# A change to a kernel

A Trainium2 kernel in Tile for eight cores. Each change is traced through the code before it is run; then its result is given, and at the end why.

## The inputs

From the reference program:

~~~python
kernel_name = 'mk_sandwich_d1_jaxref_r8_ac9704'
~~~

The reference program's inputs, by name, type and shape, before any split over the cores:

~~~text
L0_attn_x: bfloat16 [16, 512, 128]
L0_attn_Wq: bfloat16 [128, 512]
L0_attn_Wk: bfloat16 [128, 512]
L0_attn_Wv: bfloat16 [128, 512]
L0_attn_Wo: bfloat16 [512, 128]
L0_ffn_w1_w: bfloat16 [512, 128]
L0_ffn_w1_s: bfloat16 [512]
L0_ffn_w2_w: bfloat16 [512, 128]
L0_ffn_w2_s: bfloat16 [512]
L0_ffn_h1_w: bfloat16 [512, 512]
L0_ffn_h1_s: bfloat16 [512]
L0_ffn_h2_w: bfloat16 [512, 512]
L0_ffn_h2_s: bfloat16 [512]
L0_ffn_w3_w: bfloat16 [128, 512]
L0_ffn_w3_s: bfloat16 [128]
~~~

## The kernel

This version passes the check below.

~~~python
import numpy as np
import ml_dtypes
import concourse.bass as bass
import concourse.tile as tile
from concourse import mybir
BF = mybir.dt.bfloat16
F = mybir.dt.float32
AF = mybir.ActivationFunctionType
OP = mybir.AluOpType
GAMMA = 0.99
EPS = 1e-5
ACT_P = (
    (("As", 0), ("Ms", 0), ("A2", 0)),
    (("As", 0), ("Ms", 0), ("A2", 0), ("Ms", 1)),
)
NB = 2
T = 512
def input_shard_spec():
    return {"L0_attn_x": (("core_a", "core_b", "hbm"), None, None)}
def _tables():
    p = np.arange(128)
    j = np.arange(4)
    eps2 = EPS * GAMMA ** (-2.0 * (4 * p[:, None] + j[None, :]))
    ginv = GAMMA ** (-1.0 * (p[:, None] + 128 * j[None, :]))
    gt = np.broadcast_to(GAMMA ** np.arange(T)[None, :], (128, T))
    return np.ascontiguousarray(np.concatenate([eps2, ginv, gt], axis=1).astype(np.float32))
def kernel(tc, ins, outs):
    nc = tc.nc
    out = outs[0]
    x = ins["L0_attn_x"]
    tab_d = nc.inline_tensor(_tables(), name="ktab")
    from contextlib import ExitStack
    with ExitStack() as es:
        cp = es.enter_context(tc.sbuf_pool(name="const", bufs=1))
        wp = es.enter_context(tc.sbuf_pool(name="work", bufs=2))
        pp = es.enter_context(tc.psum_pool(name="pp", bufs=2))
        def sc_pair():
            return pp.tile([128, 1024], F, name="sc")
        def gn_bank(dt=F):
            return pp.tile([128, 512 if dt == F else 1024], dt, name="gn" if dt == F else "gnb", tag="gn", bufs=4)
        xn = cp.tile([128, NB, 4, 128], BF, name="xn")
        tab = cp.tile([128, 8 + T], F, name="tab")
        wqkv = cp.tile([128, 3, 512], BF, name="wqkv")
        Wo = cp.tile([128, 4, 128], BF, name="Wo")
        nc.sync.dma_start(out=xn[:, 0], in_=x[0].rearrange("(p j) d -> p j d", j=4))
        nc.scalar.dma_start(out=wqkv[:, 0], in_=ins["L0_attn_Wq"][:, :])
        nc.sync.dma_start(out=wqkv[:, 1], in_=ins["L0_attn_Wk"][:, :])
        nc.sync.dma_start(out=wqkv[:, 2], in_=ins["L0_attn_Wv"][:, :])
        nc.sync.dma_start(out=tab[:], in_=tab_d[:])
        nc.sync.dma_start(out=xn[:, 1], in_=x[1].rearrange("(p j) d -> p j d", j=4))
        raw = {}
        raw_h = cp.tile([128, 2, 4, 512], BF, name="raw_h", tag="every0")
        for n, ko, ki in (("w1", 4, 1), ("w2", 4, 1), ("h1", 4, 4), ("h2", 4, 4), ("w3", 1, 4)):
            w = raw_h[:, int(n[1]) - 1] if n in ("h1", "h2") else cp.tile([128, ko, ki * 128], BF, name="raw_" + n)[:]
            nc.sync.dma_start(out=w, in_=ins[f"L0_ffn_{n}_w"].rearrange("(k p) i -> p k i", p=128))
            sv = cp.tile([128, ko], BF, name="s_" + n)
            nc.sync.dma_start(out=sv[:], in_=ins[f"L0_ffn_{n}_s"].rearrange("(k p) -> p k", p=128))
            raw[n] = (w, sv, ko, ki)
        nc.sync.dma_start(out=Wo[:], in_=ins["L0_attn_Wo"].rearrange("(g p) d -> p g d", p=128))
        eps2 = tab[:, 0:4]
        ginv = tab[:, 4:8]
        gt = tab[:, 8:8 + T]
        eps1 = cp.tile([128, 4], F, name="eps1")
        nc.vector.memset(eps1[:], EPS)
        mhalf = cp.tile([128, 4], F, name="mhalf")
        nc.vector.memset(mhalf[:], -0.5)
        warm = cp.tile([128, 4], F, name="warm")
        nc.gpsimd.tensor_tensor(warm[:], eps1[:], mhalf[:], op=OP.pow)
        ident = cp.tile([128, 128], BF, name="ident")
        m_le = cp.tile([128, 128], BF, name="m_le")
        m_lt = cp.tile([128, 128], BF, name="m_lt")
        m_bd = cp.tile([128, 128], BF, name="m_bd")
        for m in (ident, m_le, m_lt, m_bd):
            nc.vector.memset(m[:], 1.0)
        tri = dict(pattern=[[1, 128]], fill=0.0, base=0, channel_multiplier=-1)
        nc.gpsimd.affine_select(ident[:], ident[:], compare_op=OP.is_equal, **tri)
        nc.gpsimd.affine_select(m_le[:], m_le[:], compare_op=OP.is_ge, **tri)
        nc.gpsimd.affine_select(m_lt[:], m_lt[:], compare_op=OP.is_gt, **tri)
        bd3 = m_bd[:].rearrange("p (b r) -> p b r", r=32)
        nc.gpsimd.affine_select(bd3, bd3, pattern=[[-32, 4], [0, 32]], compare_op=OP.is_ge, fill=0.0, base=0, channel_multiplier=1)
        nc.gpsimd.affine_select(bd3, bd3, pattern=[[32, 4], [0, 32]], compare_op=OP.is_ge, fill=0.0, base=31, channel_multiplier=-1)
        wT = {}
        def prep_scale(n, k0, k1):
            w, sv, ko, ki = raw[n]
            for k in range(k0, k1):
                if ki * ko > 4:
                    nc.vector.tensor_scalar(w[:, k], w[:, k], sv[:, k:k + 1], None, op0=OP.mult)
                else:
                    nc.gpsimd.tensor_tensor(w[:, k], w[:, k], sv[:, k:k + 1].broadcast_to([128, ki * 128]), op=OP.mult)
        def prep_tr(n, i0, per, eng):
            w, sv, ko, ki = raw[n]
            if n not in wT:
                wT[n] = cp.tile([128, ki, ko * 128], BF, name="T_" + n)
            ps = gn_bank(BF)
            for i in range(i0, i0 + per):
                for k in range(ko):
                    c = ((i - i0) * ko + k) * 128
                    nc.tensor.transpose(ps[:, c:c + 128], w[:, k, i * 128:(i + 1) * 128], ident[:])
            dst = wT[n][:, i0:i0 + per].rearrange("p a b -> p (a b)")
            if eng:
                nc.vector.tensor_copy(dst, ps[:, 0:512])
            else:
                nc.scalar.copy(dst, ps[:, 0:512])
        def all_prep():
            prep_scale("w1", 0, 4)
            prep_scale("w2", 0, 4)
            yield
            prep_tr("w1", 0, 1, 1)
            prep_scale("w3", 0, 1)
            yield
            prep_tr("w2", 0, 1, 0)
            prep_scale("h1", 0, 2)
            yield
            prep_tr("w3", 0, 4, 1)
            prep_scale("h1", 2, 4)
            yield
            for i in range(4):
                prep_tr("h1", i, 1, i % 2)
                prep_scale("h2", i, i + 1)
                yield
            for i in range(4):
                prep_tr("h2", i, 1, i % 2)
                yield
        def rstd_of(mv, eps_ap, name):
            r = wp.tile([128, 4], F, name=name)
            ea = eps1[:] if eps_ap is None else eps_ap
            nc.gpsimd.tensor_tensor(r[:], mv[:, :, 1], ea, op=OP.add)
            nc.gpsimd.tensor_tensor(r[:], r[:], mhalf[:], op=OP.pow)
            return r
        def stats(src4, name):
            st = wp.tile([128, 4, 6], F, name=name + "_st")
            mv = wp.tile([128, 4, 2], F, name=name + "_mv")
            for j in range(4):
                nc.vector.bn_stats(st[:, j], src4[:, j])
                nc.vector.bn_aggr(mv[:, j], st[:, j])
            return mv
        def norm_steps(src4, name, dst_view):
            mv = stats(src4, name)
            r = rstd_of(mv, None, name + "_r")
            yield
            xh = wp.tile([128, 4, 128], BF, name=name + "_xh")
            for j in range(4):
                nc.vector.tensor_scalar(xh[:, j], src4[:, j], mv[:, j, 0:1], r[:, j:j + 1], op0=OP.subtract, op1=OP.mult)
            ps = gn_bank(BF)
            for j in range(4):
                nc.tensor.transpose(ps[:, j * 128:(j + 1) * 128], xh[:, j], ident[:])
            yield
            nc.vector.tensor_copy(dst_view, ps[:, 0:512].rearrange("d (j p) -> d j p", j=4))
            yield
        class Unit:
            def __init__(self, b, g, xT, oT):
                self.b, self.g, self.xT, self.oT = b, g, xT, oT
                self.acts = ACT_P[(b * 4 + g) % len(ACT_P)]
            def pT(self):
                gc = slice(self.g * 128, (self.g + 1) * 128)
                out = []
                for w in range(2):
                    ps = gn_bank()
                    nc.tensor.matmul(ps[:], wqkv[:, w, gc], self.xT[:], start=True, stop=True)
                    t = wp.tile([128, T], BF, name="qkT"[w] + "T", bufs=3)
                    nc.scalar.copy(t[:], ps[:])
                    out.append(t)
                self.qT, self.kT = out
            def pN(self):
                gc = slice(self.g * 128, (self.g + 1) * 128)
                gb = ginv.unsqueeze(2).broadcast_to([128, 4, 128])
                out = []
                for w in (1, 2, 0):
                    ps = gn_bank()
                    for i in range(4):
                        nc.tensor.matmul(ps[:, i * 128:(i + 1) * 128], self.xT[:, i * 128:(i + 1) * 128], wqkv[:, w, gc], start=True, stop=True, skip_group_check=True)
                    t = wp.tile([128, 4, 128], BF, name="qkv"[w] + "n", bufs=3)
                    pv = ps[:].rearrange("p (i d) -> p i d", i=4)
                    if w == 2:
                        nc.vector.tensor_tensor(t[:], pv, gb, op=OP.mult)
                    else:
                        nc.scalar.copy(t[:], pv)
                    if w == 1:
                        self.kw = wp.tile([128, 4, 128], BF, name="kw", bufs=3)
                        nc.gpsimd.tensor_tensor(self.kw[:], t[:], gb, op=OP.mult)
                    out.append(t)
                self.kn, self.vn, self.qn = out
            def state(self, lh, rh, name):
                ps = gn_bank()
                for i in range(3):
                    for n in range(i, 3):
                        nc.tensor.matmul(ps[:, n * 128:(n + 1) * 128], lh[:, i], rh[:, i],
                                         start=(i == 0 and n == 0), stop=True, skip_group_check=True)
                t = wp.tile([128, 3, 128], BF, name=name)
                nc.vector.tensor_tensor(t[:], ps[:, 0:384].rearrange("p (n d) -> p n d", n=3),
                                        m_bd[:].unsqueeze(1).broadcast_to([128, 3, 128]), op=OP.mult)
                return t
            def scores(self, lT, rT, strict, nm, bufs):
                t = wp.tile([128, 4, 4, 128], BF, name=nm, bufs=bufs)
                for hp in range(2):
                    ps = sc_pair()
                    for i in range(4):
                        for h in (2 * hp, 2 * hp + 1):
                            c = (h % 2) * 512 + i * 128
                            nc.tensor.matmul(ps[:, c:c + 128],
                                             lT[32 * h:32 * h + 32, i * 128:(i + 1) * 128],
                                             rT[32 * h:32 * h + 32, i * 128:(i + 1) * 128],
                                             start=True, stop=True, skip_group_check=True)
                    bv = ps[:].rearrange("p (s t) -> p s t", t=128)
                    tv = t[:, 2 * hp:2 * hp + 2].rearrange("p h s t -> p (h s) t")
                    if (nm, hp) in self.acts:
                        nc.scalar.copy(tv, bv)
                        nc.gpsimd.affine_select(tv, tv, pattern=[[0, 8], [1, 128]],
                                                compare_op=OP.is_gt if strict else OP.is_ge,
                                                fill=0.0, base=0, channel_multiplier=-1)
                    else:
                        nc.vector.tensor_tensor(tv, bv, (m_lt if strict else m_le)[:].unsqueeze(1).broadcast_to([128, 8, 128]), op=OP.mult)
                return t
            def intra(self, bank, lh, mat):
                for i in range(4):
                    for h in range(4):
                        nc.tensor.matmul(bank[32 * h:32 * h + 32, i * 128:(i + 1) * 128], lh[:, i, h * 32:h * 32 + 32], mat[:, h, i],
                                         start=False, stop=True, skip_group_check=True)
            def inter(self, bank, S, R, first):
                for i in range(1, 4):
                    nc.tensor.matmul(bank[:, i * 128:(i + 1) * 128], S[:, i - 1], R[:, i * 128:(i + 1) * 128],
                                     start=(first and i == 1), stop=True, skip_group_check=True)
            def sA(self):
                self.As = self.scores(self.kT, self.qT, False, "As", 3)
            def sM(self):
                self.Ms = self.scores(self.qT, self.kT, True, "Ms", 2)
            def sA2(self):
                self.A2 = self.scores(self.qT, self.wT, False, "A2", 2)
            def sCS(self):
                self.Ss = self.state(self.kn, self.kw, "Ss")
                self.Cs = self.state(self.qn, self.vn, "Cs")
            def sG(self):
                self.Gs = self.state(self.kn, self.Yn, "Gs")
            def sw(self):
                wb = gn_bank()
                self.inter(wb, self.Ss, self.qT, True)
                self.intra(wb, self.kw, self.As)
                self.wT = wp.tile([128, T], BF, name="wT")
                nc.vector.tensor_tensor(self.wT[:], wb[:], gt, op=OP.mult)
            def sY(self):
                yb = gn_bank()
                for i in range(1, 4):
                    nc.tensor.matmul(yb[:, i * 128:(i + 1) * 128], self.kT[:, i * 128:(i + 1) * 128], self.Cs[:, i - 1],
                                     start=(i == 1), stop=True, skip_group_check=True)
                for i in range(4):
                    for h in range(4):
                        nc.tensor.matmul(yb[:, i * 128 + h * 32:i * 128 + h * 32 + 32], self.Ms[:, h, i], self.vn[:, i, h * 32:h * 32 + 32],
                                         start=False, stop=True, skip_group_check=True)
                self.Yn = wp.tile([128, 4, 128], BF, name="Yn")
                nc.scalar.mul(self.Yn[:].rearrange("p i d -> p (i d)"), yb[:], -1.0)
            def so(self):
                bank = gn_bank()
                self.inter(bank, self.Cs, self.wT, True)
                self.inter(bank, self.Gs, self.qT, False)
                self.intra(bank, self.Yn, self.As)
                self.intra(bank, self.vn, self.A2)
                nc.scalar.copy(self.oT[:, self.g], bank[:])
        def post_steps(b, oT, res):
            ps = gn_bank()
            for j in range(4):
                for g in range(4):
                    nc.tensor.matmul(ps[:, j * 128:(j + 1) * 128],
                                     oT[:, g].rearrange("p (t j) -> p j t", j=4)[:, j], Wo[:, g],
                                     start=(g == 0), stop=(g == 3))
            yield
            y4 = ps[:].rearrange("p (j d) -> p j d", j=4)
            mv = stats(y4, "ln2")
            r = rstd_of(mv, eps2, "ln2_r")
            yield
            yl = wp.tile([128, 4, 128], BF, name="yl")
            for j in range(4):
                nc.vector.tensor_scalar(yl[:, j], y4[:, j], mv[:, j, 0:1], r[:, j:j + 1], op0=OP.subtract, op1=OP.mult)
            x2 = wp.tile([128, 4, 128], F, name="x2")
            nc.vector.tensor_tensor(x2[:], yl[:], xn[:, b], op=OP.add)
            x2T = wp.tile([128, T], BF, name="x2T")
            yield
            yield from norm_steps(x2, "ln3", x2T[:].rearrange("d (j p) -> d j p", j=4))
            h0 = wp.tile([128, 4, T], BF, name="h0", bufs=1)
            for k in range(4):
                p1, p2 = gn_bank(), gn_bank()
                for nm, p in (("w1", p1), ("w2", p2)):
                    nc.tensor.matmul(p[:], wT[nm][:, 0, k * 128:(k + 1) * 128], x2T[:], start=True, stop=True)
                g = wp.tile([128, T], BF, name="silu")
                nc.scalar.activation(g[:], p1[:], AF.Silu)
                nc.vector.tensor_tensor(h0[:, k], p2[:], g[:], op=OP.mult)
                yield
            cur = h0
            for n in ("h1", "h2"):
                nx = wp.tile([128, 4, T], BF, name="act_" + n, bufs=1)
                for k in range(4):
                    p = gn_bank()
                    for i in range(4):
                        nc.tensor.matmul(p[:], wT[n][:, i, k * 128:(k + 1) * 128], cur[:, i], start=(i == 0), stop=(i == 3))
                    nc.scalar.activation(nx[:, k], p[:], AF.Gelu)
                    yield
                cur = nx
            ps = gn_bank()
            for j in range(4):
                for i in range(4):
                    nc.tensor.matmul(ps[:, j * 128:(j + 1) * 128], cur[:, i, j * 128:(j + 1) * 128], wT["w3"][:, i],
                                     start=(i == 0), stop=(i == 3))
            y4 = ps[:].rearrange("p (j d) -> p j d", j=4)
            mv = stats(y4, "ln4")
            r = rstd_of(mv, None, "ln4_r")
            yield
            yl = wp.tile([128, 4, 128], BF, name="yl4")
            for j in range(4):
                nc.vector.tensor_scalar(yl[:, j], y4[:, j], mv[:, j, 0:1], r[:, j:j + 1], op0=OP.subtract, op1=OP.mult)
            final = cp.tile([128, 4, 128], BF, name=f"final{b}")
            nc.vector.tensor_tensor(final[:], yl[:], x2[:], op=OP.add)
            res.append(final)
            yield
        every = [cp.tile([128, 8, 512], BF, name=f"every{b}", tag=f"every{b}") for b in range(NB)]
        def send(b, final):
            with tc.collective(replica_groups=[list(range(8))], shared_outs=[every[b][:]], sems=1) as cc:
                (recv,) = cc.sems
                cc.remote_dma_broadcast_einops(every[b][:], final[:].rearrange("p j d -> p (j d)"), remote_sem=recv, repeat="R p f -> S p R f")
                cc.wait_inc(recv, 16, acquire=[every[b][:]])
            ov = out.rearrange("(r b) (p j) d -> p r b (j d)", b=NB, j=4)
            for r in range(0, 8, 4):
                nc.sync.dma_start(out=ov[:, r:r + 4, b], in_=every[b][:, r:r + 4])
        xTs = [wp.tile([128, T], BF, name="xT") for _ in range(NB)]
        oTs = [wp.tile([128, 4, T], BF, name="oT") for _ in range(NB)]
        U = [Unit(b, g, xTs[b], oTs[b]) for b in range(NB) for g in range(4)]
        ln1 = [norm_steps(xn[:, b], "ln1", xTs[b][:].rearrange("d (p j) -> d j p", j=4)) for b in range(NB)]
        done = []
        prep = all_prep()
        post = post_steps(0, oTs[0], done)
        side = [None]
        per = (0, 2, 2, 2, 1, 1, 2, 2)
        def run_side(k):
            for _ in range(k):
                if side[0] is not None and next(side[0], "end") == "end":
                    side[0] = None
        ET = mybir.EngineType
        with tc.manual_schedule(engines={ET.PE, ET.Activation, ET.DVE, ET.Pool}):
            for _ in ln1[0]:
                pass
            U[0].pT()
            U[0].pN()
            next(ln1[1])
            U[0].sA()
            next(ln1[1])
            U[1].pT()
            U[0].sM()
            next(ln1[1])
            U[0].sCS()
            U[1].pN()
            for n in range(8):
                if n == 1:
                    side[0] = prep
                has1, has2 = n + 1 < 8, n + 2 < 8
                if has1:
                    U[n + 1].sA()
                U[n].sw()
                if n > 0:
                    U[n - 1].so()
                if n == 4:
                    side[0] = post
                run_side(per[n])
                if has1:
                    U[n + 1].sM()
                U[n].sY()
                if has1:
                    U[n + 1].sCS()
                run_side(per[n])
                U[n].sA2()
                if has2:
                    U[n + 2].pT()
                U[n].sG()
                if has2:
                    U[n + 2].pN()
                run_side(per[n])
            U[7].so()
            run_side(100)
        send(0, done[0])
        for _ in post_steps(1, oTs[1], done):
            pass
        send(1, done[1])
~~~

## The check

Each version is built for the chip and then run in the instruction-level simulator with its race detector on. The run must end, and the outputs must be finite and agree with the reference within bounds. A version can fail by a data race, a semaphore race, a deadlock, NaN or inf, wrong values, a read of memory that it has not written, or a refusal by the build. The simulator fills memory that was never written with NaN and refuses most reads of bytes that still belong to an earlier tile. Tile gives a tile its slot at its first write; tiles of one tag take their slots in the order in which the code first writes them, while other ready work may be reordered; a deadlock over slots is found when the kernel is built.

## Change 1, to the kernel above

~~~diff
--- before.py
+++ after.py
@@ -20,7 +20,7 @@
 def _tables():
     p = np.arange(128)
     j = np.arange(4)
-    eps2 = EPS * GAMMA ** (-2.0 * (4 * p[:, None] + j[None, :]))
+    eps2 = EPS * GAMMA ** (-2.0 * (2 * p[:, None] + 256 * (j // 2)[None, :] + (j % 2)[None, :]))
     ginv = GAMMA ** (-1.0 * (p[:, None] + 128 * j[None, :]))
     gt = np.broadcast_to(GAMMA ** np.arange(T)[None, :], (128, T))
     return np.ascontiguousarray(np.concatenate([eps2, ginv, gt], axis=1).astype(np.float32))
@@ -38,21 +38,21 @@
             return pp.tile([128, 1024], F, name="sc")
         def gn_bank(dt=F):
             return pp.tile([128, 512 if dt == F else 1024], dt, name="gn" if dt == F else "gnb", tag="gn", bufs=4)
-        xn = cp.tile([128, NB, 4, 128], BF, name="xn")
+        xn = cp.tile([128, NB, 2, 2, 128], BF, name="xn")
         tab = cp.tile([128, 8 + T], F, name="tab")
         wqkv = cp.tile([128, 3, 512], BF, name="wqkv")
         Wo = cp.tile([128, 4, 128], BF, name="Wo")
-        nc.sync.dma_start(out=xn[:, 0], in_=x[0].rearrange("(p j) d -> p j d", j=4))
+        xv = x.rearrange("b (h p j) d -> p b h j d", h=2, j=2)
+        nc.sync.dma_start(out=xn[:, 0], in_=xv[:, 0])
         nc.scalar.dma_start(out=wqkv[:, 0], in_=ins["L0_attn_Wq"][:, :])
         nc.sync.dma_start(out=wqkv[:, 1], in_=ins["L0_attn_Wk"][:, :])
         nc.sync.dma_start(out=wqkv[:, 2], in_=ins["L0_attn_Wv"][:, :])
         nc.sync.dma_start(out=tab[:], in_=tab_d[:])
-        nc.sync.dma_start(out=xn[:, 1], in_=x[1].rearrange("(p j) d -> p j d", j=4))
+        nc.sync.dma_start(out=xn[:, 1], in_=xv[:, 1])
         raw = {}
-        raw_h = cp.tile([128, 2, 4, 512], BF, name="raw_h", tag="every0")
         for n, ko, ki in (("w1", 4, 1), ("w2", 4, 1), ("h1", 4, 4), ("h2", 4, 4), ("w3", 1, 4)):
-            w = raw_h[:, int(n[1]) - 1] if n in ("h1", "h2") else cp.tile([128, ko, ki * 128], BF, name="raw_" + n)[:]
-            nc.sync.dma_start(out=w, in_=ins[f"L0_ffn_{n}_w"].rearrange("(k p) i -> p k i", p=128))
+            w = cp.tile([128, ko, ki * 128], BF, name="raw_" + n)
+            nc.sync.dma_start(out=w[:], in_=ins[f"L0_ffn_{n}_w"].rearrange("(k p) i -> p k i", p=128))
             sv = cp.tile([128, ko], BF, name="s_" + n)
             nc.sync.dma_start(out=sv[:], in_=ins[f"L0_ffn_{n}_s"].rearrange("(k p) -> p k", p=128))
             raw[n] = (w, sv, ko, ki)
@@ -66,6 +66,8 @@
         nc.vector.memset(mhalf[:], -0.5)
         warm = cp.tile([128, 4], F, name="warm")
         nc.gpsimd.tensor_tensor(warm[:], eps1[:], mhalf[:], op=OP.pow)
+        zero = cp.tile([128, 512], BF, name="zero")
+        nc.vector.memset(zero[:], 0.0)
         ident = cp.tile([128, 128], BF, name="ident")
         m_le = cp.tile([128, 128], BF, name="m_le")
         m_lt = cp.tile([128, 128], BF, name="m_lt")
@@ -73,12 +75,14 @@
         for m in (ident, m_le, m_lt, m_bd):
             nc.vector.memset(m[:], 1.0)
         tri = dict(pattern=[[1, 128]], fill=0.0, base=0, channel_multiplier=-1)
-        nc.gpsimd.affine_select(ident[:], ident[:], compare_op=OP.is_equal, **tri)
-        nc.gpsimd.affine_select(m_le[:], m_le[:], compare_op=OP.is_ge, **tri)
-        nc.gpsimd.affine_select(m_lt[:], m_lt[:], compare_op=OP.is_gt, **tri)
         bd3 = m_bd[:].rearrange("p (b r) -> p b r", r=32)
-        nc.gpsimd.affine_select(bd3, bd3, pattern=[[-32, 4], [0, 32]], compare_op=OP.is_ge, fill=0.0, base=0, channel_multiplier=1)
-        nc.gpsimd.affine_select(bd3, bd3, pattern=[[32, 4], [0, 32]], compare_op=OP.is_ge, fill=0.0, base=31, channel_multiplier=-1)
+        def build_ident():
+            nc.gpsimd.affine_select(ident[:], ident[:], compare_op=OP.is_equal, **tri)
+            nc.gpsimd.affine_select(m_le[:], m_le[:], compare_op=OP.is_ge, **tri)
+        def build_masks():
+            nc.gpsimd.affine_select(m_lt[:], m_lt[:], compare_op=OP.is_gt, **tri)
+            nc.gpsimd.affine_select(bd3, bd3, pattern=[[-32, 4], [0, 32]], compare_op=OP.is_ge, fill=0.0, base=0, channel_multiplier=1)
+            nc.gpsimd.affine_select(bd3, bd3, pattern=[[32, 4], [0, 32]], compare_op=OP.is_ge, fill=0.0, base=31, channel_multiplier=-1)
         wT = {}
         def prep_scale(n, k0, k1):
             w, sv, ko, ki = raw[n]
@@ -122,84 +126,101 @@
                 prep_tr("h2", i, 1, i % 2)
                 yield
         def rstd_of(mv, eps_ap, name):
-            r = wp.tile([128, 4], F, name=name)
-            ea = eps1[:] if eps_ap is None else eps_ap
-            nc.gpsimd.tensor_tensor(r[:], mv[:, :, 1], ea, op=OP.add)
-            nc.gpsimd.tensor_tensor(r[:], r[:], mhalf[:], op=OP.pow)
+            r = wp.tile([128, 2], F, name=name)
+            nc.gpsimd.tensor_tensor(r[:], mv[:, :, 1], eps_ap, op=OP.add)
+            nc.gpsimd.tensor_tensor(r[:], r[:], mhalf[:, 0:2], op=OP.pow)
             return r
-        def stats(src4, name):
-            st = wp.tile([128, 4, 6], F, name=name + "_st")
-            mv = wp.tile([128, 4, 2], F, name=name + "_mv")
-            for j in range(4):
-                nc.vector.bn_stats(st[:, j], src4[:, j])
+        def stats(src2, name):
+            st = wp.tile([128, 2, 6], F, name=name + "_st")
+            mv = wp.tile([128, 2, 2], F, name=name + "_mv")
+            for j in range(2):
+                nc.vector.bn_stats(st[:, j], src2[:, j])
+            for j in range(2):
                 nc.vector.bn_aggr(mv[:, j], st[:, j])
             return mv
-        def norm_steps(src4, name, dst_view):
-            mv = stats(src4, name)
-            r = rstd_of(mv, None, name + "_r")
-            yield
-            xh = wp.tile([128, 4, 128], BF, name=name + "_xh")
-            for j in range(4):
-                nc.vector.tensor_scalar(xh[:, j], src4[:, j], mv[:, j, 0:1], r[:, j:j + 1], op0=OP.subtract, op1=OP.mult)
+        def normed(dst, src2, mv, r):
+            for j in range(2):
+                nc.vector.tensor_scalar(dst[:, j], src2[:, j], mv[:, j, 0:1], r[:, j:j + 1], op0=OP.subtract, op1=OP.mult)
+        def norm_steps(src2, name, dst_view, gap):
+            mv = stats(src2, name)
+            r = rstd_of(mv, eps1[:, 0:2], name + "_r")
+            for _ in range(gap):
+                yield
+            xh = wp.tile([128, 2, 128], BF, name=name + "_xh")
+            normed(xh, src2, mv, r)
             ps = gn_bank(BF)
-            for j in range(4):
+            for j in range(2):
                 nc.tensor.transpose(ps[:, j * 128:(j + 1) * 128], xh[:, j], ident[:])
-            yield
-            nc.vector.tensor_copy(dst_view, ps[:, 0:512].rearrange("d (j p) -> d j p", j=4))
-            yield
+            if gap:
+                yield
+            nc.vector.tensor_copy(dst_view, ps[:, 0:256].rearrange("d (j p) -> d j p", j=2))
         class Unit:
-            def __init__(self, b, g, xT, oT):
-                self.b, self.g, self.xT, self.oT = b, g, xT, oT
-                self.acts = ACT_P[(b * 4 + g) % len(ACT_P)]
+            def __init__(self, idx, b, h, gp, xT, oT, prev):
+                self.b, self.h, self.gp, self.oT, self.prev = b, h, gp, oT, prev
+                self.xT = xT[:, 256 * h:256 * h + 256]
+                self.acts = ACT_P[idx % len(ACT_P)]
+                self.gc = [slice((2 * gp + gl) * 128, (2 * gp + gl + 1) * 128) for gl in range(2)]
             def pT(self):
-                gc = slice(self.g * 128, (self.g + 1) * 128)
                 out = []
                 for w in range(2):
                     ps = gn_bank()
-                    nc.tensor.matmul(ps[:], wqkv[:, w, gc], self.xT[:], start=True, stop=True)
-                    t = wp.tile([128, T], BF, name="qkT"[w] + "T", bufs=3)
+                    for gl in range(2):
+                        nc.tensor.matmul(ps[:, gl * 256:(gl + 1) * 256], wqkv[:, w, self.gc[gl]], self.xT, start=True, stop=True, skip_group_check=True)
+                    t = wp.tile([128, 512], BF, name="qk"[w] + "T", bufs=3)
                     nc.scalar.copy(t[:], ps[:])
                     out.append(t)
                 self.qT, self.kT = out
             def pN(self):
-                gc = slice(self.g * 128, (self.g + 1) * 128)
-                gb = ginv.unsqueeze(2).broadcast_to([128, 4, 128])
+                gb = ginv[:, 2 * self.h:2 * self.h + 2].unsqueeze(2).broadcast_to([128, 2, 256])
+                cols = slice(self.gp * 256, self.gp * 256 + 256)
                 out = []
                 for w in (1, 2, 0):
                     ps = gn_bank()
-                    for i in range(4):
-                        nc.tensor.matmul(ps[:, i * 128:(i + 1) * 128], self.xT[:, i * 128:(i + 1) * 128], wqkv[:, w, gc], start=True, stop=True, skip_group_check=True)
-                    t = wp.tile([128, 4, 128], BF, name="qkv"[w] + "n", bufs=3)
-                    pv = ps[:].rearrange("p (i d) -> p i d", i=4)
+                    for i in range(2):
+                        nc.tensor.matmul(ps[:, i * 256:(i + 1) * 256], self.xT[:, i * 128:(i + 1) * 128], wqkv[:, w, cols], start=True, stop=True, skip_group_check=True)
+                    t = wp.tile([128, 2, 256], BF, name="qkv"[w] + "n", bufs=5)
+                    pv = ps[:].rearrange("p (i d) -> p i d", i=2)
                     if w == 2:
                         nc.vector.tensor_tensor(t[:], pv, gb, op=OP.mult)
                     else:
                         nc.scalar.copy(t[:], pv)
                     if w == 1:
-                        self.kw = wp.tile([128, 4, 128], BF, name="kw", bufs=3)
+                        self.kw = wp.tile([128, 2, 256], BF, name="kw", bufs=5)
                         nc.gpsimd.tensor_tensor(self.kw[:], t[:], gb, op=OP.mult)
                     out.append(t)
                 self.kn, self.vn, self.qn = out
-            def state(self, lh, rh, name):
+            def state_a(self, lh, rh, name):
                 ps = gn_bank()
-                for i in range(3):
-                    for n in range(i, 3):
-                        nc.tensor.matmul(ps[:, n * 128:(n + 1) * 128], lh[:, i], rh[:, i],
-                                         start=(i == 0 and n == 0), stop=True, skip_group_check=True)
-                t = wp.tile([128, 3, 128], BF, name=name)
-                nc.vector.tensor_tensor(t[:], ps[:, 0:384].rearrange("p (n d) -> p n d", n=3),
-                                        m_bd[:].unsqueeze(1).broadcast_to([128, 3, 128]), op=OP.mult)
+                t = wp.tile([128, 2, 2, 128], BF, name=name)
+                if self.h == 1:
+                    L, R = getattr(self.prev, lh), getattr(self.prev, rh)
+                    for i in range(2):
+                        for gl in range(2):
+                            c = slice(gl * 128, (gl + 1) * 128)
+                            nc.tensor.matmul(ps[:, c], L[:, i, c], R[:, i, c], start=(i == 0 and gl == 0), stop=True, skip_group_check=True)
+                    self.evac_state(t[:, 0], ps)
+                return ps, t, lh, rh
+            def state_b(self, part):
+                ps, t, lh, rh = part
+                L, R = getattr(self, lh), getattr(self, rh)
+                for gl in range(2):
+                    c = slice(gl * 128, (gl + 1) * 128)
+                    nc.tensor.matmul(ps[:, c], L[:, 0, c], R[:, 0, c], start=(self.h == 0 and gl == 0), stop=True, skip_group_check=True)
+                self.evac_state(t[:, 1], ps)
                 return t
+            def evac_state(self, dst, ps):
+                nc.vector.tensor_tensor(dst, ps[:, 0:256].rearrange("p (g d) -> p g d", g=2),
+                                        m_bd[:].unsqueeze(1).broadcast_to([128, 2, 128]), op=OP.mult)
             def scores(self, lT, rT, strict, nm, bufs):
                 t = wp.tile([128, 4, 4, 128], BF, name=nm, bufs=bufs)
                 for hp in range(2):
                     ps = sc_pair()
-                    for i in range(4):
+                    for s in range(4):
                         for h in (2 * hp, 2 * hp + 1):
-                            c = (h % 2) * 512 + i * 128
+                            c = (h % 2) * 512 + s * 128
                             nc.tensor.matmul(ps[:, c:c + 128],
-                                             lT[32 * h:32 * h + 32, i * 128:(i + 1) * 128],
-                                             rT[32 * h:32 * h + 32, i * 128:(i + 1) * 128],
+                                             lT[32 * h:32 * h + 32, s * 128:(s + 1) * 128],
+                                             rT[32 * h:32 * h + 32, s * 128:(s + 1) * 128],
                                              start=True, stop=True, skip_group_check=True)
                     bv = ps[:].rearrange("p (s t) -> p s t", t=128)
                     tv = t[:, 2 * hp:2 * hp + 2].rearrange("p h s t -> p (h s) t")
@@ -212,168 +233,209 @@
                         nc.vector.tensor_tensor(tv, bv, (m_lt if strict else m_le)[:].unsqueeze(1).broadcast_to([128, 8, 128]), op=OP.mult)
                 return t
             def intra(self, bank, lh, mat):
-                for i in range(4):
+                for s in range(4):
+                    gl, il = s // 2, s % 2
                     for h in range(4):
-                        nc.tensor.matmul(bank[32 * h:32 * h + 32, i * 128:(i + 1) * 128], lh[:, i, h * 32:h * 32 + 32], mat[:, h, i],
+                        c0 = gl * 128 + h * 32
+                        nc.tensor.matmul(bank[32 * h:32 * h + 32, s * 128:(s + 1) * 128], lh[:, il, c0:c0 + 32], mat[:, h, s],
                                          start=False, stop=True, skip_group_check=True)
+            def inter_slots(self):
+                return [(gl, il, slice((2 * gl + il) * 128, (2 * gl + il + 1) * 128)) for il in ((1,) if self.h == 0 else (0, 1)) for gl in range(2)]
             def inter(self, bank, S, R, first):
-                for i in range(1, 4):
-                    nc.tensor.matmul(bank[:, i * 128:(i + 1) * 128], S[:, i - 1], R[:, i * 128:(i + 1) * 128],
-                                     start=(first and i == 1), stop=True, skip_group_check=True)
+                for n, (gl, il, c) in enumerate(self.inter_slots()):
+                    nc.tensor.matmul(bank[:, c], S[:, il, gl], R[:, c], start=(first and n == 0), stop=True, skip_group_check=True)
             def sA(self):
                 self.As = self.scores(self.kT, self.qT, False, "As", 3)
             def sM(self):
                 self.Ms = self.scores(self.qT, self.kT, True, "Ms", 2)
             def sA2(self):
                 self.A2 = self.scores(self.qT, self.wT, False, "A2", 2)
-            def sCS(self):
-                self.Ss = self.state(self.kn, self.kw, "Ss")
-                self.Cs = self.state(self.qn, self.vn, "Cs")
-            def sG(self):
-                self.Gs = self.state(self.kn, self.Yn, "Gs")
-            def sw(self):
-                wb = gn_bank()
-                self.inter(wb, self.Ss, self.qT, True)
-                self.intra(wb, self.kw, self.As)
-                self.wT = wp.tile([128, T], BF, name="wT")
-                nc.vector.tensor_tensor(self.wT[:], wb[:], gt, op=OP.mult)
+            def cs_a(self):
+                self.pS = self.state_a("kn", "kw", "Ss")
+                self.pC = self.state_a("qn", "vn", "Cs")
+            def cs_b(self):
+                self.Ss = self.state_b(self.pS)
+                self.Cs = self.state_b(self.pC)
+            def g_a(self):
+                self.pG = self.state_a("kn", "Yn", "Gs")
+            def g_b(self):
+                self.Gs = self.state_b(self.pG)
+            def w_inter(self):
+                self.wb = gn_bank()
+                self.inter(self.wb, self.Ss, self.qT, True)
+            def w_intra(self):
+                self.intra(self.wb, self.kw, self.As)
+                self.wT = wp.tile([128, 512], BF, name="wT")
+                nc.vector.tensor_tensor(self.wT[:].rearrange("p (g t) -> p g t", g=2), self.wb[:].rearrange("p (g t) -> p g t", g=2),
+                                        gt[:, self.h * 256:self.h * 256 + 256].unsqueeze(1).broadcast_to([128, 2, 256]), op=OP.mult)
             def sY(self):
                 yb = gn_bank()
-                for i in range(1, 4):
-                    nc.tensor.matmul(yb[:, i * 128:(i + 1) * 128], self.kT[:, i * 128:(i + 1) * 128], self.Cs[:, i - 1],
-                                     start=(i == 1), stop=True, skip_group_check=True)
-                for i in range(4):
+                for n, (gl, il, c) in enumerate(self.inter_slots()):
+                    nc.tensor.matmul(yb[:, (il * 2 + gl) * 128:(il * 2 + gl + 1) * 128], self.kT[:, c], self.Cs[:, il, gl],
+                                     start=(n == 0), stop=True, skip_group_check=True)
+                for s in range(4):
+                    gl, il = s // 2, s % 2
                     for h in range(4):
-                        nc.tensor.matmul(yb[:, i * 128 + h * 32:i * 128 + h * 32 + 32], self.Ms[:, h, i], self.vn[:, i, h * 32:h * 32 + 32],
+                        c0 = gl * 128 + h * 32
+                        nc.tensor.matmul(yb[:, il * 256 + c0:il * 256 + c0 + 32], self.Ms[:, h, s], self.vn[:, il, c0:c0 + 32],
                                          start=False, stop=True, skip_group_check=True)
-                self.Yn = wp.tile([128, 4, 128], BF, name="Yn")
+                self.Yn = wp.tile([128, 2, 256], BF, name="Yn", bufs=5)
                 nc.scalar.mul(self.Yn[:].rearrange("p i d -> p (i d)"), yb[:], -1.0)
-            def so(self):
-                bank = gn_bank()
-                self.inter(bank, self.Cs, self.wT, True)
-                self.inter(bank, self.Gs, self.qT, False)
-                self.intra(bank, self.Yn, self.As)
-                self.intra(bank, self.vn, self.A2)
-                nc.scalar.copy(self.oT[:, self.g], bank[:])
-        def post_steps(b, oT, res):
+            def o_inter(self):
+                self.ob = gn_bank()
+                self.inter(self.ob, self.Cs, self.wT, True)
+                self.inter(self.ob, self.Gs, self.qT, False)
+            def o_intra(self):
+                self.intra(self.ob, self.Yn, self.As)
+                self.intra(self.ob, self.vn, self.A2)
+                nc.scalar.copy(self.oT[:, 2 * self.gp:2 * self.gp + 2].rearrange("p g t -> p (g t)"), self.ob[:])
+        def post_steps(b, h, oT, send, gap):
             ps = gn_bank()
-            for j in range(4):
+            for j in range(2):
                 for g in range(4):
                     nc.tensor.matmul(ps[:, j * 128:(j + 1) * 128],
-                                     oT[:, g].rearrange("p (t j) -> p j t", j=4)[:, j], Wo[:, g],
+                                     oT[:, g].rearrange("p (t j) -> p j t", j=2)[:, j], Wo[:, g],
                                      start=(g == 0), stop=(g == 3))
             yield
-            y4 = ps[:].rearrange("p (j d) -> p j d", j=4)
-            mv = stats(y4, "ln2")
-            r = rstd_of(mv, eps2, "ln2_r")
-            yield
-            yl = wp.tile([128, 4, 128], BF, name="yl")
-            for j in range(4):
-                nc.vector.tensor_scalar(yl[:, j], y4[:, j], mv[:, j, 0:1], r[:, j:j + 1], op0=OP.subtract, op1=OP.mult)
-            x2 = wp.tile([128, 4, 128], F, name="x2")
-            nc.vector.tensor_tensor(x2[:], yl[:], xn[:, b], op=OP.add)
-            x2T = wp.tile([128, T], BF, name="x2T")
-            yield
-            yield from norm_steps(x2, "ln3", x2T[:].rearrange("d (j p) -> d j p", j=4))
-            h0 = wp.tile([128, 4, T], BF, name="h0", bufs=1)
-            for k in range(4):
+            y2 = ps[:, 0:256].rearrange("p (j d) -> p j d", j=2)
+            mv = stats(y2, "ln2")
+            r = rstd_of(mv, eps2[:, 2 * h:2 * h + 2], "ln2_r")
+            for _ in range(gap):
+                yield
+            yl = wp.tile([128, 2, 128], BF, name="yl")
+            normed(yl, y2, mv, r)
+            x2 = wp.tile([128, 2, 128], F, name="x2", bufs=3)
+            nc.vector.tensor_tensor(x2[:], yl[:], xn[:, b, h], op=OP.add)
+            x2T = wp.tile([128, 256], BF, name="x2T")
+            yield
+            yield from norm_steps(x2, "ln3", x2T[:].rearrange("d (j p) -> d j p", j=2), gap)
+            yield
+            h0 = wp.tile([128, 4, 256], BF, name="h0")
+            flat = lambda ap: ap.rearrange("p a t -> p (a t)")
+            for k2 in range(2):
                 p1, p2 = gn_bank(), gn_bank()
                 for nm, p in (("w1", p1), ("w2", p2)):
-                    nc.tensor.matmul(p[:], wT[nm][:, 0, k * 128:(k + 1) * 128], x2T[:], start=True, stop=True)
-                g = wp.tile([128, T], BF, name="silu")
+                    for kk in range(2):
+                        k = 2 * k2 + kk
+                        nc.tensor.matmul(p[:, kk * 256:(kk + 1) * 256], wT[nm][:, 0, k * 128:(k + 1) * 128], x2T[:], start=True, stop=True, skip_group_check=True)
+                g = wp.tile([128, 512], BF, name="silu")
                 nc.scalar.activation(g[:], p1[:], AF.Silu)
-                nc.vector.tensor_tensor(h0[:, k], p2[:], g[:], op=OP.mult)
+                nc.vector.tensor_tensor(flat(h0[:, 2 * k2:2 * k2 + 2]), p2[:], g[:], op=OP.mult)
                 yield
             cur = h0
             for n in ("h1", "h2"):
-                nx = wp.tile([128, 4, T], BF, name="act_" + n, bufs=1)
-                for k in range(4):
+                nx = wp.tile([128, 4, 256], BF, name="act_" + n)
+                for k2 in range(2):
                     p = gn_bank()
-                    for i in range(4):
-                        nc.tensor.matmul(p[:], wT[n][:, i, k * 128:(k + 1) * 128], cur[:, i], start=(i == 0), stop=(i == 3))
-                    nc.scalar.activation(nx[:, k], p[:], AF.Gelu)
+                    for kk in range(2):
+                        k = 2 * k2 + kk
+                        for i in range(4):
+                            nc.tensor.matmul(p[:, kk * 256:(kk + 1) * 256], wT[n][:, i, k * 128:(k + 1) * 128], cur[:, i], start=(i == 0), stop=(i == 3), skip_group_check=True)
+                    nc.scalar.activation(flat(nx[:, 2 * k2:2 * k2 + 2]), p[:], AF.Gelu)
                     yield
                 cur = nx
             ps = gn_bank()
-            for j in range(4):
+            for j in range(2):
                 for i in range(4):
                     nc.tensor.matmul(ps[:, j * 128:(j + 1) * 128], cur[:, i, j * 128:(j + 1) * 128], wT["w3"][:, i],
                                      start=(i == 0), stop=(i == 3))
-            y4 = ps[:].rearrange("p (j d) -> p j d", j=4)
-            mv = stats(y4, "ln4")
-            r = rstd_of(mv, None, "ln4_r")
-            yield
-            yl = wp.tile([128, 4, 128], BF, name="yl4")
-            for j in range(4):
-                nc.vector.tensor_scalar(yl[:, j], y4[:, j], mv[:, j, 0:1], r[:, j:j + 1], op0=OP.subtract, op1=OP.mult)
-            final = cp.tile([128, 4, 128], BF, name=f"final{b}")
+            yield
+            y2 = ps[:, 0:256].rearrange("p (j d) -> p j d", j=2)
+            mv = stats(y2, "ln4")
+            r = rstd_of(mv, eps1[:, 0:2], "ln4_r")
+            for _ in range(gap):
+                yield
+            yl = wp.tile([128, 2, 128], BF, name="yl4")
+            normed(yl, y2, mv, r)
+            final = cp.tile([128, 2, 128], BF, name=f"final{b}{h}")
             nc.vector.tensor_tensor(final[:], yl[:], x2[:], op=OP.add)
-            res.append(final)
-            yield
-        every = [cp.tile([128, 8, 512], BF, name=f"every{b}", tag=f"every{b}") for b in range(NB)]
-        def send(b, final):
-            with tc.collective(replica_groups=[list(range(8))], shared_outs=[every[b][:]], sems=1) as cc:
-                (recv,) = cc.sems
-                cc.remote_dma_broadcast_einops(every[b][:], final[:].rearrange("p j d -> p (j d)"), remote_sem=recv, repeat="R p f -> S p R f")
-                cc.wait_inc(recv, 16, acquire=[every[b][:]])
-            ov = out.rearrange("(r b) (p j) d -> p r b (j d)", b=NB, j=4)
+            for _ in range(gap):
+                yield
+            send(2 * b + h, final)
+        every = [cp.tile([128, 8, 256], BF, name=f"every{k}") for k in range(4)]
+        ov = out.rearrange("(r b) (h p j) d -> p b h r (j d)", b=NB, h=2, j=2)
+        def send(k, final):
+            cc.remote_dma_broadcast_einops(every[k][:], final[:].rearrange("p j d -> p (j d)"), remote_sem=cc.sems[k], repeat="R p f -> S p R f")
+        def store(k):
+            cc.wait_inc(cc.sems[k], 16, acquire=[every[k][:]])
             for r in range(0, 8, 4):
-                nc.sync.dma_start(out=ov[:, r:r + 4, b], in_=every[b][:, r:r + 4])
+                nc.sync.dma_start(out=ov[:, k // 2, k % 2, r:r + 4], in_=every[k][:, r:r + 4])
         xTs = [wp.tile([128, T], BF, name="xT") for _ in range(NB)]
-        oTs = [wp.tile([128, 4, T], BF, name="oT") for _ in range(NB)]
-        U = [Unit(b, g, xTs[b], oTs[b]) for b in range(NB) for g in range(4)]
-        ln1 = [norm_steps(xn[:, b], "ln1", xTs[b][:].rearrange("d (p j) -> d j p", j=4)) for b in range(NB)]
-        done = []
-        prep = all_prep()
-        post = post_steps(0, oTs[0], done)
-        side = [None]
-        per = (0, 2, 2, 2, 1, 1, 2, 2)
-        def run_side(k):
+        oTs = [wp.tile([128, 4, 256], BF, name="oT", bufs=4) for _ in range(4)]
+        U = []
+        for idx in range(8):
+            b, h, gp = idx // 4, (idx // 2) % 2, idx % 2
+            U.append(Unit(idx, b, h, gp, xTs[b], oTs[2 * b + h], U[idx - 2] if h else None))
+        def ln1(b, h, gap):
+            return norm_steps(xn[:, b, h], "ln1", xTs[b][:, 256 * h:256 * h + 256].rearrange("d (p j) -> d j p", j=2), gap)
+        lanes = []
+        def point(k=1):
             for _ in range(k):
-                if side[0] is not None and next(side[0], "end") == "end":
-                    side[0] = None
+                for ln in list(lanes):
+                    if next(ln, "end") == "end":
+                        lanes.remove(ln)
+        def ln1_rest():
+            for b, h in ((0, 1), (1, 0), (1, 1)):
+                yield from ln1(b, h, 2)
+                yield
         ET = mybir.EngineType
-        with tc.manual_schedule(engines={ET.PE, ET.Activation, ET.DVE, ET.Pool}):
-            for _ in ln1[0]:
-                pass
-            U[0].pT()
-            U[0].pN()
-            next(ln1[1])
-            U[0].sA()
-            next(ln1[1])
-            U[1].pT()
-            U[0].sM()
-            next(ln1[1])
-            U[0].sCS()
-            U[1].pN()
-            for n in range(8):
-                if n == 1:
-                    side[0] = prep
-                has1, has2 = n + 1 < 8, n + 2 < 8
-                if has1:
-                    U[n + 1].sA()
-                U[n].sw()
-                if n > 0:
-                    U[n - 1].so()
-                if n == 4:
-                    side[0] = post
-                run_side(per[n])
-                if has1:
-                    U[n + 1].sM()
-                U[n].sY()
-                if has1:
-                    U[n + 1].sCS()
-                run_side(per[n])
-                U[n].sA2()
-                if has2:
-                    U[n + 2].pT()
-                U[n].sG()
-                if has2:
-                    U[n + 2].pN()
-                run_side(per[n])
-            U[7].so()
-            run_side(100)
-        send(0, done[0])
-        for _ in post_steps(1, oTs[1], done):
-            pass
-        send(1, done[1])
+        with tc.collective(replica_groups=[list(range(8))], shared_outs=[e[:] for e in every], sems=4) as cc:
+            with tc.manual_schedule(engines={ET.PE, ET.Activation, ET.DVE, ET.Pool}):
+                build_ident()
+                wm = gn_bank()
+                for _ in range(12):
+                    nc.tensor.matmul(wm[:], zero[:, 0:128], zero[:], start=True, stop=True)
+                for _ in ln1(0, 0, 0):
+                    pass
+                build_masks()
+                U[0].pT()
+                U[0].pN()
+                U[1].pT()
+                U[0].sA()
+                U[1].pN()
+                U[0].sM()
+                U[0].cs_a()
+                U[0].cs_b()
+                lanes.append(ln1_rest())
+                point(2)
+                for n in range(8):
+                    if n == 0:
+                        lanes.append(all_prep())
+                    if n in (2, 4, 6):
+                        lanes.append(post_steps((n - 2) // 4, (n // 2 - 1) % 2, oTs[n // 2 - 1], send, 2))
+                    has1, has2 = n + 1 < 8, n + 2 < 8
+                    if has1:
+                        U[n + 1].sA()
+                    U[n].w_inter()
+                    if n > 0:
+                        U[n - 1].o_inter()
+                    U[n].w_intra()
+                    point()
+                    if n > 0:
+                        U[n - 1].o_intra()
+                    point()
+                    if has1:
+                        U[n + 1].sM()
+                    U[n].sY()
+                    if has1:
+                        U[n + 1].cs_a()
+                    point()
+                    U[n].g_a()
+                    if has1:
+                        U[n + 1].cs_b()
+                    point()
+                    U[n].sA2()
+                    if has2:
+                        U[n + 2].pT()
+                    U[n].g_b()
+                    point()
+                    if has2:
+                        U[n + 2].pN()
+                    point()
+                U[7].o_inter()
+                U[7].o_intra()
+                lanes.append(post_steps(1, 1, oTs[3], send, 1))
+                while lanes:
+                    point()
+                for k in range(4):
+                    store(k)
~~~

### Trace

1. Hunks in diff order.
   - `_tables`: `eps2` re-indexed for token 256h+2p+j.
   - `xn` becomes [128,NB,2,2,128], loaded through `xv`. `raw_h` (tag `every0`) goes, and each weight gets its own tile.
   - `zero` is added; the mask selects move into `build_ident` and `build_masks`.
   - `rstd_of`, `stats`, `normed`, `norm_steps`: two columns and a `gap` of yields.
   - `Unit`: now (b, h, gp), with `prev`. `state` splits into `state_a`/`state_b`, and `w_*`, `o_*`, `g_*` split likewise. Tag `gn` keeps four banks; `kn`, `vn`, `qn`, `kw`, `Yn` take bufs=5.
   - `post_steps`: per half, 256 tokens, own yields, ends in `send`.
   - `every` becomes four tiles; one collective with four semaphores.
   - Main loop: `lanes`, six `point()` calls per trip.

2. Table and token layout. `h p j` with p=128, j=2 gives token 256h+2p+j. The table column for j'=2h+j is 2p+256(j'//2)+(j'%2), the same number. `eps2[:, 2 * h:2 * h + 2]` picks it. `ln1` writes columns 2p+j of a 256-wide half through "d (p j) -> d j p". `oT` is read back by "p (t j) -> p j t" with j=2. Closed.

3. Weights. `w` is now a tile, not an AP; `w[:, k]` and `w[:, k, ...]` index it the same way, and the DMA uses `w[:]`. `zero` is set by `nc.vector.memset(zero[:], 0.0)` before the warm-up matmuls, whose bank `wm` is never read. Masks: `m_le` is built in `build_ident` before `U[0].sA()`; `m_lt` and `m_bd` in `build_masks` before `sM` and `cs_b`. Closed.

4. Does `xT` exist when `pT` reads it? `ln1_rest` needs four `next` calls per half: stats, idle, transposes, copy. Two come from `point(2)`, and calls 3 and 4 are the first two points of n=0. `U[2].pT` sits after point 4 of n=0. Half (1,0) ends at n=0 point 6, and (1,1) at n=1 point 4; `U[4].pT` is in n=2. Closed.

5. SBUF rings. `kn` of U[n-2] is last read by `U[n].g_a`, when tiles up to n+1 exist: four, with five slots. `qT` of n-1 is last read in `o_inter` of trip n, before `U[n+2].pT`; three slots suffice. `As` needs n-1, n, n+1: three. `Cs`, `Gs`, `wT` and `A2` each need at most two. Closed.

6. Accumulation over `state_a`/`state_b`. For h=1 the first matmul has `start=(i == 0 and gl == 0)`. The later ones use start false, so they go by the bank's bits as the Trainium skill's PSUM page describes: overwrite where clear, add where set. The tile stays live between the halves, so no other `start` lands in that bank. For h=0, `start` falls in `state_b`. Closed for values; the lifetime is followed in step 8.

7. `post_steps` against `oT`. At n=2 the lane is appended at the top of the trip. The order below is:
   `U[n].w_intra()`, `point()`, `U[n-1].o_intra()`, `point()`.
   The first `next` runs to the first yield, which includes `oT[:, g].rearrange(...)` for g=0..3. `U[0].o_intra` (n=1) wrote `oT[:, 0:2]`. `U[1].o_intra`, which writes `oT[:, 2:4]`, comes after that first point. Does any earlier line write columns 2 and 3? `nc.scalar.copy(self.oT[:, 2 * self.gp:...` is the only writer, and `post_steps` has no leading yield. So the Wo matmuls of g=2 and 3 read bytes never written. The tile already has a slot from U[0], so the partial read need not stop the build; the simulator would meet it. The same holds at n=4 and n=6.

8. Slots of `gn`, four banks. Inside `manual_schedule` for PE, ACT, DVE and Pool, the code's order is taken as the engines' order. A tile is open if a later line still uses it. Calls of a gap-2 `post_steps` lane:
   - 1: Wo matmuls open a bank, last read by `normed` at call 4.
   - 7: transposes open a bank, closed by the copy at call 8.
   - 9, 10: `p1`, `p2`, closed within the call.
   - 11 to 14: one bank each, closed within the call.
   - 15: `w3` matmuls open a bank, last read by `normed` at call 18.

   Points of a trip: 1 after `w_intra`, 2 after `o_intra`, 3 after `cs_a`, 4 after `g_a` and `cs_b`, 5 after `g_b`, 6 after `pN`.

9. Trip n=2. Lane A opens its bank at point 1 and holds it to point 4. `U[3].cs_a` (h=1) opens pS and pC; point 3 allocates nothing. `U[2].g_a` (h=1) opens pG. That makes four open: exactly four banks. `cs_b` then closes two without allocating. It fits.
   n=1: pS and pC of U[2], the `ln1` transpose bank (opened at point 3), and one transient prep bank make four. It fits.
   n=5: pS and pC of U[6] with p1 and p2 of lane B call 9 make four. It fits.

10. Trip n=4: lane A calls 13 to 18, lane B calls 1 to 6. Both hold a bank between points 3 and 4. U[5] and U[4] have h=0, so `cs_a` and `g_a` write nothing, and `cs_b` adds one at a time. It fits.

11. Trip n=6: lane B (appended at n=4) makes calls 13 to 18; lane C makes calls 1 to 6.
    - Point 1: lane C opens its Wo bank, held to point 4. One open after `o_intra`.
    - `U[7].cs_a`: idx 7 has h=1, so pS and pC are written and kept for `state_b`. Three open.
    - Point 3: lane B call 15 opens its `w3` bank, held to point 6. Four open.
    - `U[6].g_a()`: idx 6 has h=1, so its matmuls make the first write of pG. A fifth bank is needed.
    
    What would free one? pS and pC need the matmuls of `U[7].cs_b()`, behind `g_a` on PE. Lane C's bank needs `normed` at point 4, behind the `evac_state` of pG on DVE. Lane B's needs `normed` at point 6, later still. Every release sits behind the blocked write, so no slot can ever come free.

12. Remaining places. `send` uses one semaphore per k, each waited for once with 16, and the four `every` tiles are distinct. The `store` waits come after all lanes have drained. In the last lane gap=1 still passes through `norm_steps`' `if gap` yield. No further fault shows here.

13. Two faults stand. The read of unwritten `oT[:, 2:4]` at n=2 shows only when the program runs. The five-bank demand on `gn` at n=6 is a cycle over slots, which the check says is found while the kernel is built, so it is met first. It rests on `manual_schedule` keeping the code's order on PE and DVE; were that loosened, the unwritten read would come first. The forecast is a deadlock over the `gn` slots at `U[6].g_a`.

Verdict before the run: it deadlocks (chance of passing: 2 in 100).

### Result

The version deadlocked.

~~~text
concourse.bass_interp.DeadlockException: Deadlock detected!
Tile gn_1988 (needed by I-1990, InstMatmult from kernel.py::200) is waiting for a slot of tag 'gn' (without tag= or offset=, a tile's tag is its name) of pool 'pp' (bufs=4); all of that tag's slots are held by gn_1858, gn_1965, gn_1972, gn_1979.
If the tiles on a line above must be live at the same time, raise bufs= for their tag or give some of them another tag.
Core 0, ins I-1991, InstMatmult from kernel.py::200 deadlocked waiting for instruction I-1990, InstMatmult from kernel.py::200 to start in instruction I-1991
Core 0, ins I-1992, InstMatmult from kernel.py::200 deadlocked waiting for instruction I-1990, InstMatmult from kernel.py::200 to start in instruction I-1992
Core 0, ins I-1994, InstTensorTensor from kernel.py::212 deadlocked waiting for instruction I-1992, InstMatmult from kernel.py::200 to complete in instruction I-1994
Core 0, ins I-1994, InstTensorTensor from kernel.py::212 deadlocked waiting for instruction I-1993, InstMatmult from kernel.py::200 to complete in instruction I-1994
Core 0, ins I-1995, InstMatmult from kernel.py::208 deadlocked waiting for instruction I-1993, InstMatmult from kernel.py::200 to start in instruction I-1995
Core 0, ins I-1996, InstMatmult from kernel.py::208 deadlocked waiting for instruction I-1995, InstMatmult from kernel.py::208 to start in instruction I-1996
Core 0, ins I-1997, InstTensorTensor from kernel.py::212 deadlocked waiting for instruction I-1996, InstMatmult 
~~~

## Trying a fix

Step 11 found it: gn_1988 is pG of U[6].g_a, first written by I-1990; gn_1858 is lane C's Wo bank, gn_1965 and gn_1972 are U[7]'s pS and pC, gn_1979 is lane B's w3 bank. Appending the post_steps lane after o_intra cures this and step 7's early oT read.

~~~diff
--- before.py
+++ after.py
@@ -402,6 +402,4 @@
                     if n == 0:
                         lanes.append(all_prep())
-                    if n in (2, 4, 6):
-                        lanes.append(post_steps((n - 2) // 4, (n // 2 - 1) % 2, oTs[n // 2 - 1], send, 2))
                     has1, has2 = n + 1 < 8, n + 2 < 8
                     if has1:
@@ -414,4 +412,6 @@
                     if n > 0:
                         U[n - 1].o_intra()
+                    if n in (2, 4, 6):
+                        lanes.append(post_steps((n - 2) // 4, (n // 2 - 1) % 2, oTs[n // 2 - 1], send, 2))
                     point()
                     if has1:
~~~

Each post_steps lane now starts at point 2, after both writers of its oT. Its w3 bank opens at point 4, behind g_a and cs_b, so n=6 peaks at four: Wo, pS, pC, pG. Call 14's bank at point 3 also makes four and closes in the call. At n=5 the w3 bank meets only wb and ob. The broadcasts inside manual_schedule are the untested risk that the deadlock hid. Chance of passing: 82 in 100.

The patched version passed the check.

The run confirms that the build no longer deadlocks and that the outputs agree; it was not run on a chip. It does not test the cure of the early `oT` read apart from the bank demand, since one move serves both. The patch cures both faults and starts each moved lane one `point()` later. The forecast's "Each post_steps lane now starts at point 2" is false: the fourth is appended after the loop. At n=6 no `gn` bank is spare.

## Why change 1 failed

The deciding rule, that a tile takes its slot at its first write and that tiles of one tag are first written in code order, is stated under The check. Once all slots are held, a first write therefore needs a release that does not itself wait for that write, either through its data or through the fixed order of an engine. Before the change `state` opened, evacuated and finished its bank in one call, so no state bank stayed open across other work.

The build stops while the instructions are being ordered, so no program exists and nothing reaches a chip.

The trace in hindsight. The forecast was right. Steps 11 and 13 decided it, and they hold. For PE the printed lines settle step 13's doubt whether code order binds: I-1991 waits for I-1990 to start, and I-1995 for I-1993. For DVE no printed line says so; that lane C's bank was never released agrees with it.

The second fault, step 7's read of `oT[:, 2:4]` before `U[1].o_intra()` writes it, was never run, because the build stopped first. The patched version does not have it: `lanes.append(post_steps(...))` now stands after `o_intra`.

To carry over. When a PSUM accumulation is split into two calls with other work interleaved under a fixed schedule, list the open banks of the tag at each point of every trip, and, wherever all `bufs` are held, check that the next first write has some release that does not wait behind it, through data or through the order of an engine. Such a release may stand later in the code, for example on another engine with nothing blocked in front of it.
